# A change to a kernel

A Trainium2 kernel in raw Bass. Each change is traced through the code before it is run; then its result is given, and at the end why.

## The inputs

From the reference program:

~~~python
kernel_name = 'mk_conv_preact_d1_conv_nchw256_f8da57'
_drawn_inputs = setup_inputs
def setup_inputs(seed: int = 0):
    np.random.seed(seed)
    _w = jnp.asarray
    def _rec_inputs():
        import jax
        import jax.numpy as jnp
        _gk = jax.random.key(seed)
        x = 7.22e-05 + 1 * jax.random.normal(jax.random.fold_in(_gk, 1), (8, 256, 64, 64), jnp.float32)
        return x
    x = _rec_inputs()
    def _L0_conv_setup():
        import jax, jax.numpy as jnp
        import numpy as np
        H = 8
        DK = 64
        L = 64
        BN_EPS = 1e-05
        def calc_reindexing_tensor(l, Lr):
            x = jnp.arange(l)[:, None, None]
            i = jnp.arange(l)[None, :, None]
            r = jnp.arange(-(Lr - 1), Lr)[None, None, :]
            return ((i - x == r) & (jnp.abs(i - x) <= Lr)).astype(jnp.float32)
        key = jax.random.key(seed)
        ks = jax.random.split(key, 6)
        b, c, x, y = (8, 256, 64, 64)
        dim_hidden = H * DK
        return {'img': jax.random.normal(ks[0], (b, c, x, y), jnp.float32), 'w_qkv': jax.random.normal(ks[1], (dim_hidden * 3, c), jnp.float32) * 0.02, 'w_out': jax.random.normal(ks[2], (c, dim_hidden), jnp.float32) * 0.02, 'b_out': jnp.zeros((c,), jnp.float32), 'rel_rows': jax.random.normal(ks[3], (2 * L - 1, DK), jnp.float32), 'rel_columns': jax.random.normal(ks[4], (2 * L - 1, DK), jnp.float32), 'bn_gamma': jnp.ones((DK,), jnp.float32), 'bn_beta': jnp.zeros((DK,), jnp.float32)}
    _L0_conv_all = _L0_conv_setup()
    _L0_conv_in = {k: v for k, v in _L0_conv_all.items() if k in ('w_qkv', 'w_out', 'b_out', 'rel_rows', 'rel_columns', 'bn_gamma', 'bn_beta', )}
    del _L0_conv_all
    return {
        "x": x,
        "L0_conv_w_qkv": _L0_conv_in["w_qkv"],
        "L0_conv_w_out": _L0_conv_in["w_out"],
        "L0_conv_b_out": _L0_conv_in["b_out"],
        "L0_conv_rel_rows": _L0_conv_in["rel_rows"],
        "L0_conv_rel_columns": _L0_conv_in["rel_columns"],
        "L0_conv_bn_gamma": _L0_conv_in["bn_gamma"],
        "L0_conv_bn_beta": _L0_conv_in["bn_beta"],
    }
def setup_inputs(seed=0):
    import zlib
    import numpy as np
    out = dict(_drawn_inputs(seed))
    spreads = {'L0_conv_b_out': (0.0, 0.8), 'L0_conv_bn_gamma': (1.0, 0.2), 'L0_conv_bn_beta': (0.0, 0.1)}
    factors = {}
    for name, (base, spread) in spreads.items():
        noise = np.random.default_rng([zlib.crc32(name.encode()), seed]).standard_normal(out[name].shape)
        drawn = base * np.exp(spread * noise) if base else spread * noise
        out[name] = jnp.asarray(drawn.astype(out[name].dtype))
    for name, factor in factors.items():
        out[name] = (out[name] * factor).astype(out[name].dtype)
    return out
~~~

## The kernel

This version passes the check below. Parts that the changes do not touch are left out, as marked.

~~~python
from contextlib import ExitStack
import concourse.bass as bass
from concourse import mybir
F32 = mybir.dt.float32
F16 = mybir.dt.float16
ALU = mybir.AluOpType
ACT = mybir.ActivationFunctionType
AX = mybir.AxisListType
P = 128
GN_EPS = 1e-5
BN_EPS = 1e-5
TINY = 1e-30
BANKS = 5
BANK = 512
YST = 2
YSQ = 2
def attention_kernel(nc, x, w_qkv_t, w_out_t, b_out, rel_rows_t, rel_cols_t, gamma, beta,
                     ident_in, group_in, parity_in, out):
    NB, C, H, W = x.shape
    CC = C // P
    DK = rel_rows_t.shape[0]
    HID = w_out_t.shape[0]
    HP = HID // P
    PIX = H * W
    HALF = W // 2
    NT = NB * HP
    NREL = 2 * W - 1
# ... lines 28 to 30 left out
    N_BN = float(NB * (HID // DK) * PIX)
    q_dram = nc.dram_tensor("q_scratch", (NT, 2, DK, 2, 2, H * HALF), F16, kind="Internal").ap()
    y_dram = nc.dram_tensor("y_scratch", (NT, 2, HALF, 2, H, DK), F32, kind="Internal").ap()
    c_dram = nc.dram_tensor("ctx_scratch", (NT, P, DK), F32, kind="Internal").ap()
    TERMS = ((0, 0), (0, 1), (1, 0))
    KV, Q, SX, YH = 2 * 8, 8, 8, 8
    fills = []
    for hp in range(HP):
        if hp == 0:
            fills += [("kv", 0, i) for i in range(KV)]
        if hp > 0:
            fills += [("yh", hp - 1, i) for i in range(YH)]
        fills += [("q", hp, i) for i in range(Q)]
        fills += [("sx", hp, i) for i in range(SX)]
        if hp + 1 < HP:
            fills += [("kv", hp + 1, i) for i in range(KV)]
    fills += [("yh", HP - 1, i) for i in range(YH)]
    NF = len(fills)
    assert NF % BANKS == 0
    pos = {f: n for n, f in enumerate(fills)}
    after_kv = {hp: pos["kv", hp, KV - 1] for hp in range(HP)}
    with ExitStack() as top:
        def sb(name, shape, dt, c=top):
            return c.enter_context(nc.sbuf_tensor(name, list(shape), dt))
        def ps(name, shape, c=top):
            return c.enter_context(nc.psum_tensor(name, list(shape), F32))
        def sem(name, c=top):
            return c.enter_context(nc.semaphore(name))
        bank = ps("bank", [P, BANKS, BANK])
        ctx_ps = ps("ctx_ps", [P, BANK])
# ... lines 61 to 91 left out
            def _(sp):
                sp.dma_start(w_f[:, :, :], w_qkv_t.rearrange("(a p) n -> p a n", p=P)).then_inc(s_ld, 16)
                sp.dma_start(wo_f[:, :, :], w_out_t.rearrange("(a p) n -> p a n", p=P)).then_inc(s_ld, 16)
                sp.dma_start(ident[:, :], ident_in[:, :]).then_inc(s_ld, 16)
                sp.dma_start(group[:, :], group_in[:, :]).then_inc(s_ld, 16)
                sp.dma_start(parity[:, :], parity_in[:, :]).then_inc(s_ld, 16)
                for g in range(2):
                    sp.dma_start(rel_in[g * 64:g * 64 + 64, 0, :], rel_rows_t[:, :]).then_inc(s_ld, 16)
                    sp.dma_start(rel_in[g * 64:g * 64 + 64, 1, :], rel_cols_t[:, :]).then_inc(s_ld, 16)
                sp.wait_ge(s_ld, 144)
            @block.gpsimd
            def _(pool):
                pool.wait_ge(s_mx, 4)
                pool.partition_all_reduce(scale_all[:, :], mx[:, :], P, bass.bass_isa.ReduceOp.max).then_inc(s_all, 1)
                pool.memset(minus_half[:, :], -0.5).then_inc(s_all, 1)
# ... lines 107 to 142 left out
        with p1, nc.Block() as block:
# ... lines 144 to 146 left out
            k_f = sb("k_f", [P, HALF, P], F32, p1)
            p_hi = sb("p_hi", [P, HALF, P], F16, p1)
            p_lo = sb("p_lo", [P, HALF, P], F16, p1)
            VW = P + 2
            v_hi = sb("v_hi", [P, 2, HALF, VW], F16, p1)
            v_lo = sb("v_lo", [P, 2, HALF, VW], F16, p1)
# ... lines 153 to 156 left out
            yst = sb("yst", [P, YST, BANK], F32, p1)
# ... lines 158 to 161 left out
            negmax = sb("negmax", [P, P], F32, p1)
            colmax = sb("colmax", [P, 1], F32, p1)
            cden = sb("cden", [P, 1], F32, p1)
            cst = sb("cst", [P, DK], F32, p1)
# ... lines 166 to 171 left out
            filled = sem("filled", p1)
            hi_done = sem("hi_done", p1)
            freed = sem("freed", p1)
# ... lines 175 to 180 left out
            x_lo_a = sem("x_lo_a", p1)
            x_lo_b = sem("x_lo_b", p1)
            kmax_done = sem("kmax_done", p1)
            small = sem("small", p1)
            max_done = sem("max_done", p1)
            shifted = sem("shifted", p1)
            exp_done = sem("exp_done", p1)
            p_hi_done = sem("p_hi_done", p1)
            p_lo_done = sem("p_lo_done", p1)
            ctx_done = sem("ctx_done", p1)
            ctx_out = sem("ctx_out", p1)
            ctx_st = sem("ctx_st", p1)
# ... lines 193 to 196 left out
            NXC = 4
            XC = PIX // NXC
            NBN = 16 + 1 + 2 + 2 + 1 + 4 + 2
            def evacuated(b, key):
                return b * NF + (BANKS + 1 + pos[key])
            xh_kv = [t[:, :, :].rearrange("p c (k y) -> p c y k", y=HALF) for t in (x_hi, x_lo)]
            xh_q = [t[:, :, :].rearrange("p c (x g y) -> p c g x y", g=2, y=HALF) for t in (x_hi, x_lo)]
            w_kv = [t[:, :, HID:3 * HID].rearrange("p c (t n) -> p c t n", t=2) for t in (w_hi, w_lo)]
            @block.sync
            def _(sp):
                def load_x(index):
                    for c in range(CC):
                        sp.dma_start(x_f[:, c, :], x_chunks[index, c]).then_inc(x_in, 16)
                sp.sem_inc(q_st, 64)
                sp.sem_inc(ctx_st, 16)
                for s in range(YST):
                    sp.sem_inc(y_st[s], 32)
                load_x(0)
                with sp.Fori(0, NB) as b:
                    sp.wait_ge(x_lo_a, (b + 1) * NXC)
                    sp.wait_ge(x_lo_b, (b + 1) * NXC)
                    load_x((b + 1) % NB)
                    for hp in range(HP):
                        t = b * HP + hp
                        sp.wait_ge(freed, evacuated(b, ("q", hp, Q - 1)))
                        for part, src in enumerate((q_hi, q_lo)):
                            for g in range(2):
                                sp.dma_start(q_dram[t].rearrange("h d l g n -> l g d h n")[part, g],
                                             src[g * 64:g * 64 + 64, :, :, :].rearrange("p h x y -> p h (x y)")
                                             ).then_inc(q_st, 16)
                        for i in range(YH):
                            sp.wait_ge(freed, evacuated(b, ("yh", hp, i)))
                            for g in range(2):
                                sp.dma_start(
                                    y_dram[t, g, 4 * i:4 * i + 4].rearrange("y h x e -> x (y h) e"),
                                    yst[g * 64:g * 64 + 64, i % YST, :].rearrange("p (y e) -> p y e", e=DK)
                                    ).then_inc(y_st[i % YST], 16)
                        sp.wait_ge(ctx_out, t * 3 + 4)
                        sp.dma_start(c_dram[t], cst[:, :]).then_inc(ctx_st, 16)
                sp.wait_ge(q_st, 64 * (NT + 1))
                sp.wait_ge(ctx_st, 16 * (NT + 1))
                for s in range(YST):
                    sp.wait_ge(y_st[s], 32 * (NT * YH // YST + 1))
                sp.wait_ge(x_in, 16 * CC * (NB + 1))
            @block.tensor
            def _(pe):
# ... lines 243 to 247 left out
                def gn_groups(nth):
                    pe.wait_ge(bn_done, nth * NBN + 21)
                    pe.matmul(gn_ps[:, 0:4], group[:, :], mv[:, :, :].rearrange("p c k -> p (c k)"),
                              start=True, stop=True).then_inc(gn_sum, 1)
                pe.sem_inc(ctx_done, 1)
                gn_groups(0)
                with pe.Fori(0, NB) as b:
                    for n, (kind, hp, i) in enumerate(fills):
                        t = b * HP + hp
                        r = n % BANKS
                        pe.wait_ge(freed, b * NF + (n + 1))
                        if kind == "kv":
                            if hp == 0 and i == 0:
                                pe.wait_ge(x_lo_a, (b + 1) * NXC)
                                pe.wait_ge(x_lo_b, (b + 1) * NXC)
                            for j in range(2):
                                y2 = 2 * i + j
                                for c in range(CC):
                                    mm = pairs(bank[:, r, j * 256:j * 256 + 256],
                                               [s[:, c, y2] for s in xh_kv],
                                               [s[:, c, :, hp * P:hp * P + P] for s in w_kv],
                                               c == 0, c == CC - 1)
                        elif kind == "q":
                            x0, h2 = (i // 2) * 16, i % 2
# ... lines 272 to 286 left out
                        else:
                            if i == 0:
                                pe.wait_ge(freed, evacuated(b, ("sx", hp, SX - 1)))
                            for j in range(4):
                                y2 = 4 * i + j
                                for h2 in range(2):
                                    mm = pairs(bank[:, r, (2 * j + h2) * 64:(2 * j + h2) * 64 + 64],
                                               [s[:, h2 * HALF + y2, :, :].rearrange("p g x -> p (g x)") for s in (sx_hi, sx_lo)],
                                               [s[:, hp % 2, y2, h2 * 64:h2 * 64 + 64] for s in (v_hi, v_lo)],
                                               True, True)
                        mm.then_inc(filled, 1)
                        for h in range(HP):
                            if n == after_kv[h] + 2:
                                pe.wait_ge(kmax_done, (b * HP + h) * 3 + 3)
                                pe.transpose(small_ps[:, 0:P], kmax[:, :], ident[:, :]).then_inc(small, 1)
                            if n == after_kv[h] + 5:
                                pe.wait_ge(max_done, (b * HP + h) * 3 + 2)
                                pe.matmul(small_ps[:, P:2 * P], ones[:, :], diag[:, :],
                                          start=True, stop=True).then_inc(small, 1)
                        if (kind, i) == ("yh", YH - 1):
                            pe.wait_ge(p_lo_done, t * 4 + 5)
                            pe.wait_ge(ctx_out, t * 3 + 1)
                            for y2 in range(HALF):
                                for k, (a, m) in enumerate(TERMS):
                                    mm = pe.matmul(ctx_ps[:, 0:VW], (p_hi, p_lo)[a][:, y2, :],
                                                   (v_hi, v_lo)[m][:, hp % 2, y2, :],
                                                   start=(y2 == 0 and k == 0), stop=(y2 == HALF - 1 and k == 2))
                            mm.then_inc(ctx_done, 1)
                        if (kind, hp, i) == ("q", 2, 5):
                            gn_groups(b + 1)
            @block.scalar
            def _(act):
                def split_x(nth, c, piece):
                    act.wait_ge(x_norm, nth * 8 + c * NXC + piece + 1)
                    s = slice(piece * XC, piece * XC + XC)
                    act.activation(x_hi[:, c, s], x_f[:, c, s], ACT.Copy).then_inc(x_hi_done, 1)
                for m in range(8):
                    split_x(0, m // NXC, m % NXC)
                act.wait_ge(init, 4)
                with act.Fori(0, NB) as b:
                    for n, (kind, hp, i) in enumerate(fills):
                        t = b * HP + hp
                        src = bank[:, n % BANKS, :]
                        if kind == "kv" and i == 0:
                            act.wait_ge(p_lo_done, t * 4 + 1)
                        if kind == "q" and i == 0:
                            act.wait_ge(q_st, t * 64 + 64)
                        if kind == "yh":
                            act.wait_ge(sums, (t * YH + i) * 2 + 4)
                        act.wait_ge(filled, b * NF + (n + 1))
                        if kind == "kv":
                            v = src.rearrange("p (j t n) -> p j t n", j=2, t=2)
                            act.activation(k_f[:, 2 * i:2 * i + 2, :], v[:, :, 0, :], ACT.Copy)
                            act.activation(v_hi[:, hp % 2, 2 * i:2 * i + 2, 0:P], v[:, :, 1, :],
                                           ACT.Copy).then_inc(hi_done, 1)
                        elif kind == "q":
                            x0, h2 = (i // 2) * 16, i % 2
                            act.activation(q_hi[:, h2, x0:x0 + 16, :].rearrange("p x y -> p (x y)"), src,
                                           ACT.Copy).then_inc(hi_done, 1)
                        elif kind == "sx":
                            for g in range(2):
                                o = act.activation(sx_hi[:, :, g, 8 * i:8 * i + 8],
                                                   src.rearrange("p (x h) -> p h x", x=8),
                                                   ACT.Copy, scale=parity[:, g:g + 1])
                            o.then_inc(hi_done, 1)
                        else:
                            act.activation(ysq[:, i % YSQ, :], src, ACT.Square).then_inc(hi_done, 1)
                        for h in range(HP):
                            j = n - after_kv[h] - 8
                            if 0 <= j < 4:
                                c = (b * HP + h) * 4 + (j + 1)
                                act.wait_ge(shifted, c)
                                kk = k_f[:, 8 * j:8 * j + 8, :]
                                act.activation(kk, kk, ACT.Exp, scale=scale_all[:, 0:1]).then_inc(exp_done, 1)
                            j = n - after_kv[h] - 10
                            if 0 <= j < 4:
                                c = (b * HP + h) * 4 + (j + 1)
                                act.wait_ge(exp_done, c)
                                act.wait_ge(ctx_done, b * HP + (h + 1))
                                act.activation(p_hi[:, 8 * j:8 * j + 8, :], k_f[:, 8 * j:8 * j + 8, :],
                                               ACT.Copy).then_inc(p_hi_done, 1)
                        if kind in ("sx", "yh") and hp == HP - 1:
                            m = n - pos["sx", HP - 1, 0]
                            if m < 8:
                                split_x(b + 1, m // NXC, m % NXC)
            def context_out(dve, t):
                dve.wait_ge(ctx_done, t + 2)
                dve.wait_ge(ctx_st, t * 16 + 16)
                dve.reciprocal(cden[:, :], ctx_ps[:, P:P + 1]).then_inc(ctx_out, 1)
                dve.wait_ge(ctx_out, t * 3 + 2)
                for g in range(2):
                    s = slice(g * 64, g * 64 + 64)
                    dve.tensor_scalar(cst[s, :], ctx_ps[s, g * 64:g * 64 + 64], cden[s, 0:1], factors[s, 0:1],
                                      ALU.mult, ALU.mult).then_inc(ctx_out, 1)
            @block.vector
            def _(dve):
# ... lines 383 to 389 left out
                def gn_stats(nth, k):
                    c, j = k // 8, k % 8
                    if k % 8 == 0:
                        dve.wait_ge(x_in, nth * 16 * CC + 16 * CC)
                    dve.bn_stats(bn6[:, c, j, :], x_f[:, c, j * 512:j * 512 + 512]).then_inc(bn_done, 1)
                def gn_channels(nth):
                    base = nth * NBN
                    dve.wait_ge(bn_done, base + 16)
                    dve.memset(spare[:, 0:2], 0.0).then_inc(bn_done, 1)
                    for c in range(CC):
                        dve.bn_aggr(mv[:, c, :], bn6[:, c, :, :].rearrange("p a b -> p (a b)")).then_inc(bn_done, 1)
                    dve.wait_ge(bn_done, base + 19)
                    for c in range(CC):
                        dve.scalar_tensor_tensor(mv[:, c, 1:2], mv[:, c, 0:1], mv[:, c, 0:1], mv[:, c, 1:2],
                                                 ALU.mult, ALU.add).then_inc(bn_done, 1)
                def gn_scale(nth):
                    base = nth * NBN + 21
                    dve.wait_ge(gn_sum, nth + 1)
                    dve.tensor_copy(gs[:, :, :].rearrange("p c k -> p (c k)"), gn_ps[:, 0:4]).then_inc(bn_done, 1)
                    dve.wait_ge(bn_done, base + 1)
                    dve.tensor_tensor(rstd[:, :], gs[:, :, 0], gs[:, :, 0], ALU.mult).then_inc(bn_done, 1)
                    dve.wait_ge(bn_done, base + 2)
                    dve.tensor_tensor(rstd[:, :], gs[:, :, 1], rstd[:, :], ALU.subtract).then_inc(bn_done, 1)
                    dve.wait_ge(bn_done, base + 3)
                    dve.tensor_scalar(rstd[:, :], rstd[:, :], 0.0, None, ALU.max).then_inc(bn_done, 1)
                    dve.wait_ge(bn_done, base + 4)
                    dve.tensor_scalar(rstd[:, :], rstd[:, :], GN_EPS, None, ALU.add).then_inc(bn_done, 1)
                def gn_bias(nth):
                    base = nth * NBN + 21
                    dve.wait_ge(gn_root, nth + 1)
                    dve.tensor_tensor(nbias[:, :], gs[:, :, 0], rstd[:, :], ALU.mult).then_inc(bn_done, 1)
                    dve.wait_ge(bn_done, base + 6)
                    dve.tensor_scalar(nbias[:, :], nbias[:, :], -1.0, None, ALU.mult).then_inc(bn_done, 1)
                def gn_apply(nth, k):
                    c, j = k // NXC, k % NXC
                    if k == 0:
                        dve.wait_ge(bn_done, nth * NBN + NBN)
                    s = x_f[:, c, j * XC:j * XC + XC]
                    dve.tensor_scalar(s, s, rstd[:, c:c + 1], nbias[:, c:c + 1],
                                      ALU.mult, ALU.add).then_inc(x_norm, 1)
                def split_x(nth, j):
                    dve.wait_ge(x_hi_done, nth * 8 + (j + 1))
                    s = slice(j * XC, j * XC + XC)
                    dve.tensor_tensor(x_lo[:, 0, s], x_f[:, 0, s], x_hi[:, 0, s], ALU.subtract).then_inc(x_lo_a, 1)
# ... lines 434 to 439 left out
                    gn_apply(0, k)
                for j in range(NXC):
                    split_x(0, j)
                with dve.Fori(0, NB) as b:
                    for n, (kind, hp, i) in enumerate(fills):
                        t = b * HP + hp
                        src = bank[:, n % BANKS, :]
                        if kind == "yh":
                            dve.wait_ge(y_st[i % YST], (t * (YH // YST) + (i // YST + 1)) * 32)
                            dve.wait_ge(sums, (t * YH + i) * 2 + 4)
                        dve.wait_ge(hi_done, b * NF + (n + 1))
                        if kind == "kv":
                            v = src.rearrange("p (j t n) -> p j t n", j=2, t=2)
                            dve.tensor_tensor(v_lo[:, hp % 2, 2 * i:2 * i + 2, 0:P], v[:, :, 1, :],
                                              v_hi[:, hp % 2, 2 * i:2 * i + 2, 0:P], ALU.subtract).then_inc(freed, 1)
                            if i % 8 == 7:
                                j = i // 8
                                dve.tensor_reduce(kmax_halves[:, j, :],
                                                  k_f[:, 16 * j:16 * j + 16, :].rearrange("p y c -> p c y"),
                                                  AX.X, ALU.max).then_inc(kmax_done, 1)
                            if i == KV - 1:
                                dve.wait_ge(kmax_done, t * 3 + 2)
                                dve.tensor_reduce(kmax[:, :], kmax_halves[:, :, :].rearrange("p y c -> p c y"),
                                                  AX.X, ALU.max).then_inc(kmax_done, 1)
                            if hp == 2:
                                gn_stats(b + 1, i)
                            if hp == 3 and i < 8:
                                gn_apply(b + 1, i)
                        elif kind == "q":
                            x0, h2 = (i // 2) * 16, i % 2
                            dve.tensor_tensor(q_lo[:, h2, x0:x0 + 16, :].rearrange("p x y -> p (x y)"), src,
                                              q_hi[:, h2, x0:x0 + 16, :].rearrange("p x y -> p (x y)"),
                                              ALU.subtract).then_inc(freed, 1)
                            if (hp, i) == (2, 3):
                                gn_channels(b + 1)
                            if (hp, i) == (2, 7):
                                gn_scale(b + 1)
                        elif kind == "sx":
                            if (hp, i) == (2, 4):
                                gn_bias(b + 1)
                            for g in range(2):
                                s = slice(8 * i, 8 * i + 8)
                                o = dve.scalar_tensor_tensor(sx_lo[:, :, g, s],
                                                             src.rearrange("p (x h) -> p h x", x=8),
                                                             parity[:, g:g + 1], sx_hi[:, :, g, s],
                                                             ALU.mult, ALU.subtract)
                            o.then_inc(freed, 1)
                        else:
                            dve.tensor_copy(yst[:, i % YST, :], src).then_inc(freed, 1)
                        for h in range(HP):
                            th = b * HP + h
                            if n == after_kv[h] + 3:
                                dve.wait_ge(small, th * 2 + 1)
                                dve.tensor_reduce(colmax[:, :], small_ps[:, 0:P], AX.X, ALU.max,
                                                  negate=True).then_inc(max_done, 1)
                                dve.wait_ge(max_done, th * 3 + 1)
                                dve.tensor_scalar(diag[:, :], ident[:, :], colmax[:, 0:1], None,
                                                  ALU.mult).then_inc(max_done, 1)
                            if n == after_kv[h] + 6:
                                dve.wait_ge(small, th * 2 + 2)
                                dve.tensor_copy(negmax[:, :], small_ps[:, P:2 * P]).then_inc(max_done, 1)
                            j = n - after_kv[h] - 11
                            if 0 <= j < 4:
                                dve.wait_ge(p_hi_done, th * 4 + (j + 1))
                                s = slice(8 * j, 8 * j + 8)
                                dve.tensor_tensor(p_lo[:, s, :], k_f[:, s, :], p_hi[:, s, :],
                                                  ALU.subtract).then_inc(p_lo_done, 1)
                        if (kind, i) == ("q", 4) and hp > 0:
                            context_out(dve, b * HP + (hp - 1))
                        if (kind, hp) in (("sx", HP - 1), ("yh", HP - 1)):
                            m = n - pos["sx", HP - 1, 0] - 1
                            if 0 <= m < NXC:
                                split_x(b + 1, m)
                    context_out(dve, b * HP + (HP - 1))
            @block.gpsimd
            def _(pool):
                def split_x(nth, j):
                    pool.wait_ge(x_hi_done, nth * 8 + (NXC + j + 1))
                    s = slice(j * XC, j * XC + XC)
                    pool.tensor_tensor(x_lo[:, 1, s], x_f[:, 1, s], x_hi[:, 1, s], ALU.subtract).then_inc(x_lo_b, 1)
                def gn_power(nth):
                    pool.wait_ge(bn_done, nth * NBN + 26)
                    pool.tensor_tensor(rstd[:, :], rstd[:, :], minus_half[:, 0:CC], ALU.pow).then_inc(gn_root, 1)
                def shift(t, j):
                    if j == 0:
                        pool.wait_ge(max_done, t * 3 + 3)
                    kk = k_f[:, 8 * j:8 * j + 8, :]
                    pool.tensor_tensor(kk, kk, negmax[:, :].unsqueeze(1).to_broadcast([P, 8, P]),
                                       ALU.add).then_inc(shifted, 1)
                def take_sums(b, hp, i):
                    u = (b * HP + hp) * YH + i
                    pool.wait_ge(freed, evacuated(b, ("yh", hp, i)))
                    pool.wait_ge(sums, u * 2 + 5)
                    pool.tensor_tensor(acc[:, 0, :], acc[:, 0, :], yst[:, i % YST, :], ALU.add).then_inc(sums, 1)
                    pool.wait_ge(sums, u * 2 + 6)
                    pool.tensor_tensor(acc[:, 1, :], acc[:, 1, :], ysq[:, i % YSQ, :], ALU.add).then_inc(sums, 1)
                pool.memset(acc[:, :, :], 0.0).then_inc(sums, 6)
                gn_power(0)
                for j in range(NXC):
                    split_x(0, j)
                with pool.Fori(0, NB) as b:
                    for hp in range(HP):
                        if hp > 0:
                            for i in range(YH - 2):
                                take_sums(b, hp - 1, i)
                        for j in range(4):
                            shift(b * HP + hp, j)
                        if hp > 0:
                            for i in range(YH - 2, YH):
                                take_sums(b, hp - 1, i)
                        if hp == 2:
                            gn_power(b + 1)
                    for j in range(NXC):
                        split_x(b + 1, j)
                    for i in range(YH):
                        take_sums(b, HP - 1, i)
        SY, RO, PR = 8, 8, CC * 8
        fills2 = [("sy", 0, i) for i in range(SY)]
        for hp in range(HP):
# ... lines 559 to 566 left out
        YC = 4
        XY = H // YC
        XS = 4
        with ExitStack() as p2, nc.Block() as block:
# ... lines 571 to 611 left out
            NSTAT = 12
            def done2(b, key):
                return b * NF2 + (NF2 + BANKS + 1 + pos2[key])
# ... lines 615 to 828 left out
def kernel(x, L0_conv_w_qkv, L0_conv_w_out, L0_conv_b_out, L0_conv_rel_rows, L0_conv_rel_columns,
# ... lines 830 to 847 left out
    args = [nc.dram_tensor(n, a.shape, mybir.dt.from_np(a.dtype), kind="ExternalInput").ap()
            for n, a in arrays.items()]
    out = nc.dram_tensor("out", arrays["x"].shape, F32, kind="ExternalOutput").ap()
# ... lines 851 to 854 left out
~~~

## The check

Each version is built for the chip and then run in the instruction-level simulator with its race detector on. The run must end, and the outputs must be finite and agree with the reference within bounds. A version can fail by a data race, a semaphore race, a deadlock, NaN or inf, wrong values, a read of memory that it has not written, or a refusal by the build. The simulator fills memory that was never written with NaN and refuses most reads of bytes that still belong to an earlier tile.

## Change 1, to the kernel above

~~~diff
--- before.py
+++ after.py
@@ -33,22 +33,34 @@
     y_dram = nc.dram_tensor("y_scratch", (NT, 2, HALF, 2, H, DK), F32, kind="Internal").ap()
     c_dram = nc.dram_tensor("ctx_scratch", (NT, P, DK), F32, kind="Internal").ap()
     TERMS = ((0, 0), (0, 1), (1, 0))
-    KV, Q, SX, YH = 2 * 8, 8, 8, 8
-    fills = []
-    for hp in range(HP):
-        if hp == 0:
-            fills += [("kv", 0, i) for i in range(KV)]
-        if hp > 0:
-            fills += [("yh", hp - 1, i) for i in range(YH)]
-        fills += [("q", hp, i) for i in range(Q)]
-        fills += [("sx", hp, i) for i in range(SX)]
-        if hp + 1 < HP:
-            fills += [("kv", hp + 1, i) for i in range(KV)]
-    fills += [("yh", HP - 1, i) for i in range(YH)]
-    NF = len(fills)
+    KV, Q, SX, YH = 16, 8, 8, 8
+    def turn_of(first):
+        order = [("kv", 0, i) for i in range(KV)] if first else []
+        for hp in range(HP):
+            for i in range(Q):
+                order.append(("q", hp, i))
+                if not (first and hp == 0):
+                    order.append(("yh", hp - 1, i))
+            if hp == HP - 1 or (first and hp == 0):
+                order += [("sx", hp, i) for i in range(SX)] + [("kv", hp + 1, i) for i in range(KV)]
+            else:
+                for i in range(SX):
+                    order += [("sx", hp, i), ("kv", hp + 1, i)]
+                order += [("kv", hp + 1, i) for i in range(SX, KV)]
+        return order
+    first_turn, loop_turn = turn_of(True), turn_of(False)
+    last_turn = [("yh", -1, i) for i in range(YH)]
+    NF = len(loop_turn)
+    SHIFT = len(first_turn) - NF
     assert NF % BANKS == 0
-    pos = {f: n for n, f in enumerate(fills)}
-    after_kv = {hp: pos["kv", hp, KV - 1] for hp in range(HP)}
+    def at(b, key):
+        if isinstance(b, int) and b == 0:
+            return first_turn.index(key)
+        kind, hp, i = key
+        if isinstance(b, int) and b == NB and key in last_turn:
+            return b * NF + (SHIFT + i)
+        n = loop_turn.index((kind, hp, i)) if hp >= 0 or kind == "yh" else loop_turn.index((kind, HP + hp, i)) - NF
+        return b * NF + (SHIFT + n)
     with ExitStack() as top:
         def sb(name, shape, dt, c=top):
             return c.enter_context(nc.sbuf_tensor(name, list(shape), dt))
@@ -198,7 +210,17 @@
             XC = PIX // NXC
             NBN = 16 + 1 + 2 + 2 + 1 + 4 + 2
             def evacuated(b, key):
-                return b * NF + (BANKS + 1 + pos[key])
+                return at(b, key) + (BANKS + 1)
+            def bank_of(order, n):
+                return (n if order is first_turn else n + SHIFT) % BANKS
+            def chain(order, n):
+                start = [(h, n - order.index(("q", h, 0))) for h in range(HP) if order is not last_turn]
+                return [(h, j) for h, j in start if 0 <= j < 16]
+            def turns(eng, turn):
+                turn(0, first_turn)
+                with eng.Fori(1, NB) as b:
+                    turn(b, loop_turn)
+                turn(NB, last_turn)
             xh_kv = [t[:, :, :].rearrange("p c (k y) -> p c y k", y=HALF) for t in (x_hi, x_lo)]
             xh_q = [t[:, :, :].rearrange("p c (x g y) -> p c g x y", g=2, y=HALF) for t in (x_hi, x_lo)]
             w_kv = [t[:, :, HID:3 * HID].rearrange("p c (t n) -> p c t n", t=2) for t in (w_hi, w_lo)]
@@ -212,27 +234,41 @@
                 for s in range(YST):
                     sp.sem_inc(y_st[s], 32)
                 load_x(0)
-                with sp.Fori(0, NB) as b:
+                def store_y(b, hp, i):
+                    sp.wait_ge(freed, evacuated(b, ("yh", hp, i)))
+                    for g in range(2):
+                        sp.dma_start(y_dram[b * HP + hp, g, 4 * i:4 * i + 4].rearrange("y h x e -> x (y h) e"),
+                                     yst[g * 64:g * 64 + 64, i % YST, :].rearrange("p (y e) -> p y e", e=DK)
+                                     ).then_inc(y_st[i % YST], 16)
+                def store_context(t):
+                    sp.wait_ge(ctx_out, t * 3 + 4)
+                    sp.dma_start(c_dram[t], cst[:, :]).then_inc(ctx_st, 16)
+                def turn(b, order):
+                    if order is last_turn:
+                        for i in range(YH):
+                            store_y(b, -1, i)
+                        store_context(b * HP - 1)
+                        return
                     sp.wait_ge(x_lo_a, (b + 1) * NXC)
                     sp.wait_ge(x_lo_b, (b + 1) * NXC)
                     load_x((b + 1) % NB)
                     for hp in range(HP):
-                        t = b * HP + hp
+                        before = order is loop_turn or hp > 0
+                        if before:
+                            for i in range(4):
+                                store_y(b, hp - 1, i)
+                            store_context(b * HP + (hp - 1))
+                            for i in range(4, YH - 1):
+                                store_y(b, hp - 1, i)
                         sp.wait_ge(freed, evacuated(b, ("q", hp, Q - 1)))
                         for part, src in enumerate((q_hi, q_lo)):
                             for g in range(2):
-                                sp.dma_start(q_dram[t].rearrange("h d l g n -> l g d h n")[part, g],
+                                sp.dma_start(q_dram[b * HP + hp].rearrange("h d l g n -> l g d h n")[part, g],
                                              src[g * 64:g * 64 + 64, :, :, :].rearrange("p h x y -> p h (x y)")
                                              ).then_inc(q_st, 16)
-                        for i in range(YH):
-                            sp.wait_ge(freed, evacuated(b, ("yh", hp, i)))
-                            for g in range(2):
-                                sp.dma_start(
-                                    y_dram[t, g, 4 * i:4 * i + 4].rearrange("y h x e -> x (y h) e"),
-                                    yst[g * 64:g * 64 + 64, i % YST, :].rearrange("p (y e) -> p y e", e=DK)
-                                    ).then_inc(y_st[i % YST], 16)
-                        sp.wait_ge(ctx_out, t * 3 + 4)
-                        sp.dma_start(c_dram[t], cst[:, :]).then_inc(ctx_st, 16)
+                        if before:
+                            store_y(b, hp - 1, YH - 1)
+                turns(sp, turn)
                 sp.wait_ge(q_st, 64 * (NT + 1))
                 sp.wait_ge(ctx_st, 16 * (NT + 1))
                 for s in range(YST):
@@ -251,21 +287,34 @@
                               start=True, stop=True).then_inc(gn_sum, 1)
                 pe.sem_inc(ctx_done, 1)
                 gn_groups(0)
-                with pe.Fori(0, NB) as b:
-                    for n, (kind, hp, i) in enumerate(fills):
-                        t = b * HP + hp
-                        r = n % BANKS
-                        pe.wait_ge(freed, b * NF + (n + 1))
+                def context_piece(b, hp, piece):
+                    t = b * HP + hp
+                    if piece == 0:
+                        pe.wait_ge(p_lo_done, t * 4 + 5)
+                        pe.wait_ge(ctx_out, t * 3 + 1)
+                    for y2 in range(4 * piece, 4 * piece + 4):
+                        for k, (a, m) in enumerate(TERMS):
+                            mm = pe.matmul(ctx_ps[:, 0:VW], (p_hi, p_lo)[a][:, y2, :],
+                                           (v_hi, v_lo)[m][:, hp % 2, y2, :],
+                                           start=(y2 == 0 and k == 0), stop=(y2 == HALF - 1 and k == 2))
+                    if piece == 7:
+                        mm.then_inc(ctx_done, 1)
+                def turn(b, order):
+                    for n, (kind, hp, i) in enumerate(order):
+                        N = at(b, (kind, hp, i))
+                        r = bank_of(order, n)
+                        pe.wait_ge(freed, N + 1)
                         if kind == "kv":
-                            if hp == 0 and i == 0:
-                                pe.wait_ge(x_lo_a, (b + 1) * NXC)
-                                pe.wait_ge(x_lo_b, (b + 1) * NXC)
+                            if hp % HP == 0 and i == 0:
+                                image = b + hp // HP
+                                pe.wait_ge(x_lo_a, (image + 1) * NXC)
+                                pe.wait_ge(x_lo_b, (image + 1) * NXC)
                             for j in range(2):
-                                y2 = 2 * i + j
+                                y2, c0 = 2 * i + j, (hp % HP) * P
                                 for c in range(CC):
                                     mm = pairs(bank[:, r, j * 256:j * 256 + 256],
                                                [s[:, c, y2] for s in xh_kv],
-                                               [s[:, c, :, hp * P:hp * P + P] for s in w_kv],
+                                               [s[:, c, :, c0:c0 + P] for s in w_kv],
                                                c == 0, c == CC - 1)
                         elif kind == "q":
                             x0, h2 = (i // 2) * 16, i % 2
@@ -295,25 +344,22 @@
                                                [s[:, hp % 2, y2, h2 * 64:h2 * 64 + 64] for s in (v_hi, v_lo)],
                                                True, True)
                         mm.then_inc(filled, 1)
-                        for h in range(HP):
-                            if n == after_kv[h] + 2:
-                                pe.wait_ge(kmax_done, (b * HP + h) * 3 + 3)
+                        for h, j in chain(order, n):
+                            t = b * HP + h
+                            if j < 8 and not (order is first_turn and h == 0):
+                                context_piece(b, h - 1, j)
+                            if j == 1:
+                                pe.wait_ge(kmax_done, t * 3 + 3)
                                 pe.transpose(small_ps[:, 0:P], kmax[:, :], ident[:, :]).then_inc(small, 1)
-                            if n == after_kv[h] + 5:
-                                pe.wait_ge(max_done, (b * HP + h) * 3 + 2)
+                            if j == 4:
+                                pe.wait_ge(max_done, t * 3 + 2)
                                 pe.matmul(small_ps[:, P:2 * P], ones[:, :], diag[:, :],
                                           start=True, stop=True).then_inc(small, 1)
-                        if (kind, i) == ("yh", YH - 1):
-                            pe.wait_ge(p_lo_done, t * 4 + 5)
-                            pe.wait_ge(ctx_out, t * 3 + 1)
-                            for y2 in range(HALF):
-                                for k, (a, m) in enumerate(TERMS):
-                                    mm = pe.matmul(ctx_ps[:, 0:VW], (p_hi, p_lo)[a][:, y2, :],
-                                                   (v_hi, v_lo)[m][:, hp % 2, y2, :],
-                                                   start=(y2 == 0 and k == 0), stop=(y2 == HALF - 1 and k == 2))
-                            mm.then_inc(ctx_done, 1)
-                        if (kind, hp, i) == ("q", 2, 5):
-                            gn_groups(b + 1)
+                            if (h, j) == (2, 4):
+                                gn_groups(b + 1)
+                        if order is last_turn:
+                            context_piece(b, -1, n)
+                turns(pe, turn)
             @block.scalar
             def _(act):
                 def split_x(nth, c, piece):
@@ -323,17 +369,18 @@
                 for m in range(8):
                     split_x(0, m // NXC, m % NXC)
                 act.wait_ge(init, 4)
-                with act.Fori(0, NB) as b:
-                    for n, (kind, hp, i) in enumerate(fills):
+                def turn(b, order):
+                    for n, (kind, hp, i) in enumerate(order):
                         t = b * HP + hp
-                        src = bank[:, n % BANKS, :]
-                        if kind == "kv" and i == 0:
+                        r = bank_of(order, n)
+                        src = bank[:, r, :]
+                        if kind == "kv" and i == 0 and not (order is first_turn and hp == 0):
                             act.wait_ge(p_lo_done, t * 4 + 1)
                         if kind == "q" and i == 0:
                             act.wait_ge(q_st, t * 64 + 64)
                         if kind == "yh":
                             act.wait_ge(sums, (t * YH + i) * 2 + 4)
-                        act.wait_ge(filled, b * NF + (n + 1))
+                        act.wait_ge(filled, at(b, (kind, hp, i)) + 1)
                         if kind == "kv":
                             v = src.rearrange("p (j t n) -> p j t n", j=2, t=2)
                             act.activation(k_f[:, 2 * i:2 * i + 2, :], v[:, :, 0, :], ACT.Copy)
@@ -351,24 +398,20 @@
                             o.then_inc(hi_done, 1)
                         else:
                             act.activation(ysq[:, i % YSQ, :], src, ACT.Square).then_inc(hi_done, 1)
-                        for h in range(HP):
-                            j = n - after_kv[h] - 8
-                            if 0 <= j < 4:
-                                c = (b * HP + h) * 4 + (j + 1)
-                                act.wait_ge(shifted, c)
-                                kk = k_f[:, 8 * j:8 * j + 8, :]
+                        for h, j in chain(order, n):
+                            c = (b * HP + h) * 4
+                            if 7 <= j < 11:
+                                act.wait_ge(shifted, c + (j - 6))
+                                kk = k_f[:, 8 * (j - 7):8 * (j - 7) + 8, :]
                                 act.activation(kk, kk, ACT.Exp, scale=scale_all[:, 0:1]).then_inc(exp_done, 1)
-                            j = n - after_kv[h] - 10
-                            if 0 <= j < 4:
-                                c = (b * HP + h) * 4 + (j + 1)
-                                act.wait_ge(exp_done, c)
+                            if 9 <= j < 13:
+                                act.wait_ge(exp_done, c + (j - 8))
                                 act.wait_ge(ctx_done, b * HP + (h + 1))
-                                act.activation(p_hi[:, 8 * j:8 * j + 8, :], k_f[:, 8 * j:8 * j + 8, :],
-                                               ACT.Copy).then_inc(p_hi_done, 1)
-                        if kind in ("sx", "yh") and hp == HP - 1:
-                            m = n - pos["sx", HP - 1, 0]
-                            if m < 8:
-                                split_x(b + 1, m // NXC, m % NXC)
+                                s = slice(8 * (j - 9), 8 * (j - 9) + 8)
+                                act.activation(p_hi[:, s, :], k_f[:, s, :], ACT.Copy).then_inc(p_hi_done, 1)
+                        if kind == "sx" and hp == HP - 1:
+                            split_x(b + 1, i // NXC, i % NXC)
+                turns(act, turn)
             def context_out(dve, t):
                 dve.wait_ge(ctx_done, t + 2)
                 dve.wait_ge(ctx_st, t * 16 + 16)
@@ -440,14 +483,14 @@
                     gn_apply(0, k)
                 for j in range(NXC):
                     split_x(0, j)
-                with dve.Fori(0, NB) as b:
-                    for n, (kind, hp, i) in enumerate(fills):
+                def turn(b, order):
+                    for n, (kind, hp, i) in enumerate(order):
                         t = b * HP + hp
-                        src = bank[:, n % BANKS, :]
+                        src = bank[:, bank_of(order, n), :]
                         if kind == "yh":
                             dve.wait_ge(y_st[i % YST], (t * (YH // YST) + (i // YST + 1)) * 32)
                             dve.wait_ge(sums, (t * YH + i) * 2 + 4)
-                        dve.wait_ge(hi_done, b * NF + (n + 1))
+                        dve.wait_ge(hi_done, at(b, (kind, hp, i)) + 1)
                         if kind == "kv":
                             v = src.rearrange("p (j t n) -> p j t n", j=2, t=2)
                             dve.tensor_tensor(v_lo[:, hp % 2, 2 * i:2 * i + 2, 0:P], v[:, :, 1, :],
@@ -461,22 +504,18 @@
                                 dve.wait_ge(kmax_done, t * 3 + 2)
                                 dve.tensor_reduce(kmax[:, :], kmax_halves[:, :, :].rearrange("p y c -> p c y"),
                                                   AX.X, ALU.max).then_inc(kmax_done, 1)
-                            if hp == 2:
-                                gn_stats(b + 1, i)
-                            if hp == 3 and i < 8:
-                                gn_apply(b + 1, i)
+                            if hp in (1, 2) and i >= 8:
+                                gn_stats(b + 1, (hp - 1) * 8 + (i - 8))
+                            if hp == 3 and i >= 8:
+                                if i == 8:
+                                    gn_bias(b + 1)
+                                gn_apply(b + 1, i - 8)
                         elif kind == "q":
                             x0, h2 = (i // 2) * 16, i % 2
                             dve.tensor_tensor(q_lo[:, h2, x0:x0 + 16, :].rearrange("p x y -> p (x y)"), src,
                                               q_hi[:, h2, x0:x0 + 16, :].rearrange("p x y -> p (x y)"),
                                               ALU.subtract).then_inc(freed, 1)
-                            if (hp, i) == (2, 3):
-                                gn_channels(b + 1)
-                            if (hp, i) == (2, 7):
-                                gn_scale(b + 1)
                         elif kind == "sx":
-                            if (hp, i) == (2, 4):
-                                gn_bias(b + 1)
                             for g in range(2):
                                 s = slice(8 * i, 8 * i + 8)
                                 o = dve.scalar_tensor_tensor(sx_lo[:, :, g, s],
@@ -486,31 +525,40 @@
                             o.then_inc(freed, 1)
                         else:
                             dve.tensor_copy(yst[:, i % YST, :], src).then_inc(freed, 1)
-                        for h in range(HP):
+                        for h, j in chain(order, n):
                             th = b * HP + h
-                            if n == after_kv[h] + 3:
+                            if j == 2:
                                 dve.wait_ge(small, th * 2 + 1)
                                 dve.tensor_reduce(colmax[:, :], small_ps[:, 0:P], AX.X, ALU.max,
                                                   negate=True).then_inc(max_done, 1)
                                 dve.wait_ge(max_done, th * 3 + 1)
                                 dve.tensor_scalar(diag[:, :], ident[:, :], colmax[:, 0:1], None,
                                                   ALU.mult).then_inc(max_done, 1)
-                            if n == after_kv[h] + 6:
+                            if j == 5:
                                 dve.wait_ge(small, th * 2 + 2)
                                 dve.tensor_copy(negmax[:, :], small_ps[:, P:2 * P]).then_inc(max_done, 1)
-                            j = n - after_kv[h] - 11
-                            if 0 <= j < 4:
-                                dve.wait_ge(p_hi_done, th * 4 + (j + 1))
-                                s = slice(8 * j, 8 * j + 8)
+                            if 6 <= j < 10:
+                                if j == 6:
+                                    dve.wait_ge(max_done, th * 3 + 3)
+                                kk = k_f[:, 8 * (j - 6):8 * (j - 6) + 8, :]
+                                dve.tensor_tensor(kk, kk, negmax[:, :].unsqueeze(1).to_broadcast([P, 8, P]),
+                                                  ALU.add).then_inc(shifted, 1)
+                            if j == 9 and not (order is first_turn and h == 0):
+                                context_out(dve, b * HP + (h - 1))
+                            if 11 <= j < 15:
+                                dve.wait_ge(p_hi_done, th * 4 + (j - 10))
+                                s = slice(8 * (j - 11), 8 * (j - 11) + 8)
                                 dve.tensor_tensor(p_lo[:, s, :], k_f[:, s, :], p_hi[:, s, :],
                                                   ALU.subtract).then_inc(p_lo_done, 1)
-                        if (kind, i) == ("q", 4) and hp > 0:
-                            context_out(dve, b * HP + (hp - 1))
-                        if (kind, hp) in (("sx", HP - 1), ("yh", HP - 1)):
-                            m = n - pos["sx", HP - 1, 0] - 1
-                            if 0 <= m < NXC:
-                                split_x(b + 1, m)
-                    context_out(dve, b * HP + (HP - 1))
+                            if (h, j) == (2, 1):
+                                gn_channels(b + 1)
+                            if (h, j) == (2, 8):
+                                gn_scale(b + 1)
+                        if kind == "sx" and hp == HP - 1 and 1 <= i <= NXC:
+                            split_x(b + 1, i - 1)
+                    if order is last_turn:
+                        context_out(dve, b * HP - 1)
+                turns(dve, turn)
             @block.gpsimd
             def _(pool):
                 def split_x(nth, j):
@@ -520,12 +568,6 @@
                 def gn_power(nth):
                     pool.wait_ge(bn_done, nth * NBN + 26)
                     pool.tensor_tensor(rstd[:, :], rstd[:, :], minus_half[:, 0:CC], ALU.pow).then_inc(gn_root, 1)
-                def shift(t, j):
-                    if j == 0:
-                        pool.wait_ge(max_done, t * 3 + 3)
-                    kk = k_f[:, 8 * j:8 * j + 8, :]
-                    pool.tensor_tensor(kk, kk, negmax[:, :].unsqueeze(1).to_broadcast([P, 8, P]),
-                                       ALU.add).then_inc(shifted, 1)
                 def take_sums(b, hp, i):
                     u = (b * HP + hp) * YH + i
                     pool.wait_ge(freed, evacuated(b, ("yh", hp, i)))
@@ -537,22 +579,15 @@
                 gn_power(0)
                 for j in range(NXC):
                     split_x(0, j)
-                with pool.Fori(0, NB) as b:
-                    for hp in range(HP):
-                        if hp > 0:
-                            for i in range(YH - 2):
-                                take_sums(b, hp - 1, i)
-                        for j in range(4):
-                            shift(b * HP + hp, j)
-                        if hp > 0:
-                            for i in range(YH - 2, YH):
-                                take_sums(b, hp - 1, i)
-                        if hp == 2:
+                def turn(b, order):
+                    for kind, hp, i in order:
+                        if kind == "yh":
+                            take_sums(b, hp, i)
+                        if (kind, hp, i) == ("yh", 1, YH - 1):
                             gn_power(b + 1)
-                    for j in range(NXC):
-                        split_x(b + 1, j)
-                    for i in range(YH):
-                        take_sums(b, HP - 1, i)
+                        if kind == "sx" and hp == HP - 1 and i >= NXC:
+                            split_x(b + 1, i - NXC)
+                turns(pool, turn)
         SY, RO, PR = 8, 8, CC * 8
         fills2 = [("sy", 0, i) for i in range(SY)]
         for hp in range(HP):
~~~

### Trace

1. Hunks in order.
- Fill list: `turn_of` gives `first_turn` and `loop_turn`, and `last_turn` is a list of its own; `at` replaces `pos`.
- Helpers `bank_of`, `chain`, `turns`.
- sync: stores of `yst`, `cst` and `q_hi/q_lo` reordered.
- tensor: ctx matmuls cut into `context_piece`; `kv` of the next pair and next image moved up; `gn_groups` moved.
- scalar: exp and `p_hi` steps keyed on `chain`; `split_x` on `sx`.
- vector: statistics, shift, `p_lo` and `context_out` moved; shift comes from gpsimd.
- gpsimd: `shift` removed, sums interleaved.

2. Lengths. HP = 512/128 = 4. The loop turn holds 4·(8 q + 8 yh + 8 sx + 16 kv) = 160 = NF; 160 % 5 = 0. First: 16 + 160 − 8 = 168, SHIFT = 8. The q/yh block of hp 0 in the loop turn is positions 0–15, with `yh(-1,i)` at 2i+1. At b = 1, n = 0, `at` gives 160+8+0 = 168, which follows 167. At NB the `yh` fills sit at NB·160+8+i; the last loop turn ends at 7·160+8+159 = 1287 and 8·160+8 = 1288. Contiguous. Banks: loop `(n+8)%5` equals 168+n mod 5, and later turns add 160. Last: 1288+n is congruent to n+8. Consistent.

3. `at` with cross-turn keys. Loop `("kv",4,i)` is literally in the list. The key `("sx",-1,7)`, used by PE for `yh(-1,0)`, takes `loop_turn.index(("sx",3,7)) − NF`. For hp = 3 sx comes whole, then kv(4). In the last turn that key is not in `last_turn`, so n is negative and b·NF+8+n names turn 7's sx. At b = 1 it gives 168+index−160; first-turn sx(3,7) lies 24 from the end in both lists, so it matches. Is `evacuated(b, ("yh",hp-1,i))` at b = 0 present? hp−1 ≥ 0 there, so `first_turn.index` finds it. `yh(-1)` in the loop has kind yh and is found directly. The first-turn `order is` checks use identical list objects.

4. kv indices. For hp = 4 t = b·4+4 and `hp % 2` = 0, the next image's first pair. In the first turn, hp 0 kv, then q(0) ×8, sx(0) ×8, kv(1) ×16, q(1)/yh(0), sx(1)/kv(2) and so on. kmax counts: kv(4) uses t·3+2, right, since kv appear in t order.

5. Does kv(hp+1), filled during sx(hp), overwrite live buffers? k_f: scalar waits `p_lo_done ≥ t*4+1` at kv i = 0, with t the new pair; p_lo_done's initial increment is 1, as the old code waited t·4+1 and passed at t = 0. That means all p_lo of pair t−1 are done, so k_f reads are over. Is it reachable? The chain of h starts at q(h,0); p_lo is at j = 11–14. In a q/yh block of 16 positions j = 0–15, so p_lo is issued before kv(h+1). In the first turn, h = 0: q(0) ×8 then sx ×8, j to 15, then kv(1). Reachable. `chain` filters 0 ≤ j < 16.

6. v_hi/v_lo have two slots, `hp % 2`. kv(h+1) writes slot (h+1)%2, last used by pair h−1. PE readers of pair h−1: its `yh(h-1)` and `context_piece(b,h-1,0..7)`, both within q(h)'s block. The kv(h+1) evacuation on scalar waits `filled` for kv(h+1), issued on PE after those yh and the context pieces (j < 8). Is completion ordered? Matmuls complete in program order by the TensorE page of the Trainium skill. The vector write to v_lo waits `hi_done`. Ordered.

7. p_hi/p_lo. p_hi of pair h is written at j = 9–12 after `ctx_done ≥ b*HP+(h+1)`. ctx_done starts at 1 and pair t adds one; value t+1 means pairs 0..t−1 done, so context of t−1 is done. PE issues it at j = 7, and scalar waits at j = 9. p_lo follows through p_hi_done. `context_piece(b,h-1,0)` at j = 0 waits `p_lo_done ≥ (t-1)*4+5`, all four of t−1, reached at j = 14 of the preceding chain. `ctx_out ≥ (t-1)*3+1`: t−2's context_out, at j = 9 earlier. Last turn: `context_piece(b,-1,n)` has t = 8·4−1 = 31. Its ctx_out wait 94 = 31·3+1, and `hp % 2` = 1 for −1. Fine.

8. Is the accumulation in `ctx_ps` split by other matmuls? It is its own 2 KiB bank, so another group's `start` elsewhere does not clear it. But `gn_ps` and `small_ps` are in the omitted lines; if allocated in separate banks nothing conflicts, and the total of 5+1+1+1 = 8 banks fits that.

9. small/max chain: kmax wait at j = 1 by PE. The vector's kmax reduction sits at kv 15. PE at j = 1 waits kmax_done t·3+3 while the vector finishes kv 15, before q0. Reachable. j = 2 vector waits small t·2+1. PE j = 4 waits max_done t·3+2. j = 5 vector waits small t·2+2. Vector j = 6 waits max_done 3t+3, its own copy. `small_ps` first transpose of the next pair follows later by a whole block; negmax readers are now on vector itself.
WAR on kmax: the next kmax is written at kv(h+1) 15, long after transpose t, ordered through `small`.
Shift against pending reads: k_f was reduced by vector; kmax_done is waited by vector for halves. k_f writes by scalar: vector waits hi_done for the kv fill; v_hi follows k_f's activation on scalar, whose completion is in order in the FIFO. Exp waits `shifted`. p_lo reads k_f after p_hi_done. Exp at j=7 waits piece 0 shifted at j=6.

10. Does the shift's k_f write race the scalar's previous pair? Scalar writes precede; closed by hi_done.

11. Deadlock test for y: `yst` two slots. Vector at yh i waits `y_st[i%2] ≥ (t*4+(i//2+1))*32`, the store of i−2, and `sums ≥ u*2+4`: the initial 6 plus 2 per unit; before u, units through u−2 give 6+2(u−1) = 2u+4. Good. sync order in block h: y 0–3, context of t−1, y 4–6, q store, y 7. The context needs ctx_out (t−1)·3+4, issued at vector j = 9, that is at yh(·,4). Vector reaches j = 9 after processing yh i = 4 (position 9), which needs the store of yh 2 and sums through u−2 only; stores 0–3 are issued before the context. Position 9 = yh 4, chain runs after it. context_out needs ctx_done from PE j = 7, then frees sync. y 5 at position 11 needs the store of 3. y 6 needs 4, issued after the context. Fine. q store waits q 7 at position 14; y 7 at 15 needs the store of 5. Fine.

12. q_hi reuse: scalar waits `q_st ≥ t*64+64` at q(h,0). The store of pair t−1's q lies before yh 7, then sync goes to the next block. First turn, hp = 0: q store alone. Satisfied.

13. PE order against bank wait: PE at global N waits freed ≥ N+1 (initial 5 presumably, as `evacuated` adds BANKS+1 and the old wait was identical). PE at `yh(h-1,0)`, position 1, waits sx(h−1,7) evacuated, earlier. But sx_hi is overwritten by sx(h) after yh(h−1) all: scalar waits `filled` of sx(h,i), after yh 7. Good. When sx(0,·) follows kv(1) nothing else applies. sx_lo likewise.

14. sx reads q? PE sx reads are in omitted lines. Not shown further.

15. x buffers. x_hi/x_lo of image b are last read by q(3), sx(3), whichever use x. Scalar `split_x(b+1)` now runs at sx(3,i), i = 0..7, writing x_hi while PE runs sx(3). In the old code it also started at sx(3,0) and kv(3) was done by then. All q(3) fills precede sx(3) on PE, and scalar waited filled. Is `kv(4)` after split? Yes: PE at kv(4,0) waits x_lo_a/b for image b+1. Vector `split_x(b+1,i-1)` at sx 1..4 supplies x_lo_a; pool supplies x_lo_b at i ≥ 4 in list order.

16. x_lo writes have no wait beyond x_hi_done, which follows scalar past filled q(3).

17. x_f normalisation counts. `gn_stats(b+1,k)` now: kv(1) and kv(2), i ≥ 8, giving k 0–7, 8–15. In the first turn kv(1) exists after sx(0). In the loop kv(1) is listed in block 0, kv(2) in block 1. x_in for b+1: sync `load_x((b+1)%NB)` at turn start. x_f is free: it waits x_lo_a, x_lo_b ≥ (b+1)·4, and x_hi precedes those. But at loop turn b ≥ 1, `x_lo` for image b was done in turn b−1. Good. bn_done order: stats 16, channels at (2,1), groups at (2,4), scale at (2,8), power, bias at kv(3,8), apply.

18. Counting bn_done: channels wait base+16; chain (2,·) occurs in block 2 after kv(2). Kv(2) 15 ends block 1. Good. PE `gn_groups` at j = 4 waits nth·28+21, vector j = 1. gn_scale at j = 8 waits gn_sum. gn_power waits base+26 = 21+5, and pool does it after take_sums(1,7), which is position 15 of block 2, after j = 8. gn_bias at kv(3,8), in block 2 after it, waits gn_root. Then `gn_apply` i−8 = 0..7, waiting NBN = 28. x_norm 8 per image; scalar split_x waits it at sx(3), after.

19. Does the pool's position cause deadlock? Pool at yh 7 needs freed only; yes, reachable. At the end of turn pool split_x waits x_hi_done nth·8+4+j+1, that is scalar at sx(3,4+j). Fine; the next take_sums follows.

20. Vector at sx(3,1) `split_x(b+1,0)` waits x_hi_done from scalar sx(3,0). Fine.

21. Image tail: in turn 7 kv(4) computes image 8, a wrap to image 0; finite, its x_lo waits (b+2)·4 = 36 counts from split_x(8). v slot 0 is written while pair 31 uses slot 1. In the last turn, `chain` gives nothing, so k_f and kmax go unused. PE `yh(-1)`, then pieces; vector `context_out(31)`. `freed` and `hi_done` match. `p_lo_done` for kv hp = 4, t = 32: 129 = 4·32+1. Met.

22. Does scalar skip `act.wait_ge(p_lo_done, t*4+1)` only for the first fill? That wait was met by an initial value 1; harmless.

23. yst race: vector's yh write waits sums for ysq and yst reads plus y_st. ysq scalar waits sums too. cst: ctx_st ≥ t·16+16.

24. The unshown phase-2 lines and PE lines 243–247 and 272–286 cannot be checked for use of a removed name such as `t`. With a runtime `b`, `at` yields an affine value. `shift`'s new vector form is a plain SBUF `tensor_tensor` add on fp32, legal there.

25. Weighing: no fault found. The riskiest accesses are kv(h+1) writing k_f and the v slot early; `act.wait_ge(p_lo_done, t * 4 + 1)` and in-order PE completion behind `filled` close them. Residual risk lies in the omitted lines. The forecast is a pass.

Verdict before the run: it passes the check (chance of passing: 79 in 100).

### Result

The version passed the check.

## Why change 1 passed

A near version deadlocked:

~~~text
DeadlockException: Deadlock detected!
simulate(): machine quiescent with 42 timeline(s) still parked — deadlock:
  core 0 I-11785: parked on SemWait { wait: SyncWait { sync_type: semaphore, id: 106, ant_name: Some("hi_done"), wait_mode: sem_ge_imm, wait_value: Some(1290), wait_reg: None }, receive_overhead_ns: 7 }
  core 0 I-12487: parked on SemWait { wait: SyncWait { sync_type: semaphore, id: 107, ant_name: Some("freed"), wait_mode: sem_ge_imm, wait_value: Some(1295), wait_reg: None }, receive_overhead_ns: 8 }
[cut]
~~~

From that version to this one:

~~~diff
--- before.py
+++ after.py
@@ -58,4 +58,6 @@
             return first_turn.index(key)
         kind, hp, i = key
+        if isinstance(b, int) and b == NB and key in last_turn:
+            return b * NF + (SHIFT + i)
         n = loop_turn.index((kind, hp, i)) if hp >= 0 or kind == "yh" else loop_turn.index((kind, HP + hp, i)) - NF
         return b * NF + (SHIFT + n)
~~~

The last turn is the weak place. `loop_turn` puts `("yh", -1, i)` at index 2i+1, since q and yh alternate, while `last_turn` holds eight yh fills in a row. Every engine takes its targets on `freed`, `filled` and `hi_done` from `at`, so the rule, from the code, is that `at` must equal the running count of fills. The added `return b * NF + (SHIFT + i)` gives 8·160+8+i = 1288+i for b == NB, following 1287.

The near version gives 1288+2i+1. With freed holding 5 credits at the start (inferred from `+ (BANKS + 1)`), 1288 evacuations make it 1293. PE passes 1290 and 1292, fills twice (`filled` 1290), then parks on 1294. Scalar passes 1290 for the first fill (hi_done 1289), then needs `filled` 1292. Vector needs hi_done 1289+1 = 1290: the parked value in the message. Freed stays 1293, and `evacuated` asks 1289+6 = 1295: the message's other value, likely the first `store_y` on sync or the first `take_sums` on gpsimd. The PE and scalar parks are computed, since the message is cut.

In this version vector asks 1289 and `evacuated` 1294, both reached.

On a chip. No chip run of this version is shown, and a pass in the simulator leaves that open.

The trace in hindsight. The forecast was right, and step 2 decided it: "8·160+8 = 1288. Contiguous" is exactly what the near version lacks. Step 25 ranks the early `k_f` and v-slot writes as riskiest and passes over that line.

False: step 3, "first-turn sx(3,7) lies 24 from the end in both lists". It is 17 from the end: index 143 of 160 and 151 of 168. The match holds, as 8+143 = 151. Step 13, "When sx(0,·) follows kv(1)": in `first_turn` all of sx(0) precedes kv(1), and in `loop_turn` they interleave from sx(0,0). Step 19, "Pool at yh 7 needs freed only": `take_sums` also waits on `sums`, which only gpsimd itself raises, and the `gn_power` after yh(1,7) waits on `bn_done`; both counts are reached, so its conclusion stands.

Steps 8, 14, 15 and 24 rest on left-out lines, and step 13's "initial 5 presumably" and step 22's initial 1 are inferred. The pass settles these doubts for the simulator only.

To carry over. When a fill list is split into first, loop and last turns that order the same keys differently, compute the key-to-position function for each turn and check it against the running fill count on every semaphore that counts fills, the last turn above all.
